# A change to a kernel

A Trainium2 kernel in raw Bass. Each change is traced through the code before it is run; then its result is given, and at the end why.

## The inputs

From the reference program:

~~~python
kernel_name = 'mk_adj_preln_d1_adj_r2_1bf779'
_drawn_inputs = setup_inputs
def setup_inputs(seed: int=0):
    np.random.seed(seed)
    _w = jnp.asarray
    def _rec_inputs():
        import jax
        import jax.numpy as jnp
        _gk = jax.random.key(seed)
        x = 0.0002141 + 1 * jax.random.normal(jax.random.fold_in(_gk, 1), (128, 64, 384), jnp.float32)
        _a = jax.random.bernoulli(jax.random.fold_in(_gk, 2), 0.125, (128, 64, 64))
        _a = jnp.logical_or(_a, jnp.swapaxes(_a, -1, -2))
        _a = jnp.logical_or(_a, jnp.eye(64, dtype=bool))
        adj = _a.astype(jnp.int32)
        return (x, adj)
    x, adj = _rec_inputs()
    def _L0_gnn_setup():
        import jax, jax.numpy as jnp
        import numpy as np
        B, S, HID, DEP, DS, NTYPES = (8, 128, 384, 64, 384, 45)
        NEG = -1000000000.0
        key = jax.random.key(seed)
        ks = jax.random.split(key, 10)
        sc = lambda fan_in: 1.0 / np.sqrt(fan_in)
        return {'h': jax.random.normal(ks[0], (B, S, HID), dtype=jnp.float32), 'dep_type_matrix': jax.random.randint(ks[1], (B, S, S), 0, NTYPES), 'dep_emb_table': jax.random.normal(ks[2], (NTYPES, DEP), dtype=jnp.float32), 'W1_w': jax.random.normal(ks[3], (HID + DEP, DS), dtype=jnp.float32) * sc(HID + DEP), 'W1_b': jnp.zeros((DS,), dtype=jnp.float32), 'W2_w': jax.random.normal(ks[4], (HID + DEP, DS), dtype=jnp.float32) * sc(HID + DEP), 'W2_b': jnp.zeros((DS,), dtype=jnp.float32), 'gcn_w': jax.random.normal(ks[5], (HID, HID), dtype=jnp.float32) * sc(HID), 'gcn_b': jnp.zeros((HID,), dtype=jnp.float32), 'Wo_w': jax.random.normal(ks[6], (DS, HID), dtype=jnp.float32) * sc(DS), 'Wo_b': jnp.zeros((HID,), dtype=jnp.float32)}
    _L0_gnn_all = _L0_gnn_setup()
    _L0_gnn_in = {k: v for k, v in _L0_gnn_all.items() if k in ('dep_emb_table', 'W1_w', 'W1_b', 'W2_w', 'W2_b', 'gcn_w', 'gcn_b', 'Wo_w', 'Wo_b')}
    del _L0_gnn_all
    return {'x': x, 'adj': adj, 'L0_gnn_dep_emb_table': _L0_gnn_in['dep_emb_table'], 'L0_gnn_W1_w': _L0_gnn_in['W1_w'], 'L0_gnn_W1_b': _L0_gnn_in['W1_b'], 'L0_gnn_W2_w': _L0_gnn_in['W2_w'], 'L0_gnn_W2_b': _L0_gnn_in['W2_b'], 'L0_gnn_gcn_w': _L0_gnn_in['gcn_w'], 'L0_gnn_gcn_b': _L0_gnn_in['gcn_b'], 'L0_gnn_Wo_w': _L0_gnn_in['Wo_w'], 'L0_gnn_Wo_b': _L0_gnn_in['Wo_b']}
def setup_inputs(seed=0):
    import zlib
    import numpy as np
    out = dict(_drawn_inputs(seed))
    spreads = {'L0_gnn_W1_b': (0.0, 0.1),
     'L0_gnn_W2_b': (0.0, 0.1),
     'L0_gnn_gcn_b': (0.0, 0.1),
     'L0_gnn_Wo_b': (0.0, 0.1)}
    factors = {}
    for name, (base, spread) in spreads.items():
        noise = np.random.default_rng([zlib.crc32(name.encode()), seed]).standard_normal(out[name].shape)
        drawn = base * np.exp(spread * noise) if base else spread * noise
        out[name] = jnp.asarray(drawn.astype(out[name].dtype))
    for name, factor in factors.items():
        out[name] = (out[name] * factor).astype(out[name].dtype)
    return out
~~~

## The kernel

This version passes the check below. Parts that the changes do not touch are left out, as marked.

~~~python
import concourse.bass as bass
from concourse import mybir
from contextlib import ExitStack
def gnn_layer_program(nc, x, adj, emb, W1, b1, W2, b2, gcn_w, gcn_b, Wo, bo, out):
    f32, f16, i32 = mybir.dt.float32, mybir.dt.float16, mybir.dt.int32
    ALU, ACT, AX = mybir.AluOpType, mybir.ActivationFunctionType, mybir.AxisListType
    P = 128
    GRAPHS, S, D = x.shape
    NT, DE = emb.shape
    DC = D // P
    KT = 4
    GT = P // S
    N = KT * P
    HALF = GRAPHS // GT // 2
    NSUP = GRAPHS * S // N
# ... lines 16 to 18 left out
    H_SCALE = 2.0 ** 10
    W_TOP = 2.0 ** 13
    PROJ = 2.0 ** -18
    A_SCALE = 2.0 ** 14
    Z_DOWN = 2.0 ** -14
    Y_SCALE = H_SCALE * PROJ
# ... lines 25 to 35 left out
    with ctx:
        def sb(name, shape, dt=f32):
            return ctx.enter_context(nc.sbuf_tensor(name, shape, dt))
        def sem(name):
# ... lines 40 to 46 stand in the diff
        bo_all = sb("bo_all", [P, 1, D])
        ident = sb("ident", [P, P])
        ident16 = sb("ident16", [P, P], f16)
        ones = sb("ones", [P, P])
        peak_part = sb("peak_part", [P, DC + 3])
# ... lines 52 to 62 left out
        scale = sb("scale", [P, 3])
# ... lines 64 to 73 left out
        gw_hi = sb("gw_hi", [P, DC, D + 1], f16)
        gw_lo = sb("gw_lo", [P, DC, D + 1], f16)
        wo_hi = sb("wo_hi", [P, DC, D], f16)
        wo_lo = sb("wo_lo", [P, DC, D], f16)
        x_all = sb("x_all", [P, NSUP, KT, D])
# ... lines 79 to 83 left out
        w1_raw, w2_raw, w1T = (x_all[:, NSUP - 4 + n, 0:DC, :] for n in range(3))
# ... lines 85 to 90 stand in the diff
        root_sq = sb("root_sq", [P, KT])[:, :]
# ... lines 92 to 96 left out
        ln_mul = sb("ln_mul", [P, KT])[:, :]
        ln_add = sb("ln_add", [P, KT])[:, :]
        h_tok = sb("h_tok", [P, KT, D])
        h_parts = sb("h_parts", [P, KT, 2, D], f16)
        hT = [sb(f"hT{b}", [P, KT * 2 * DC, P], f16) for b in range(2)]
        hT_parts = [t[:, :, :].rearrange("p (k n c) t -> p k n c t", k=KT, n=2) for t in hT]
        g_parts = sb("g_parts", [P, DC, KT * GT, 2, S], f16)
        hg_hi = sb("hg_hi", [P, KT, D], f16)
        hg_lo = sb("hg_lo", [P, KT, D], f16)
        hg_parts = sb("hg_parts", [P, KT, GT, D], f16)
        row_term = sb("row_term", [P, KT])
# ... lines 108 to 113 left out
        att_parts = sb("att_parts", [P, KT, 2, S], f16)
        attT_parts = sb("attT_parts", [P, KT, GT, S], f16)
        attT_hi = sb("attT_hi", [P, KT, GT, S], f16)
        z_hi = sb("z_hi", [P, DC, N], f16)
        z_lo = sb("z_lo", [P, DC, N], f16)
        norm_scratch = wider(NSUP - 7)
# ... lines 120 to 143 left out
        bank = [ctx.enter_context(nc.psum_tensor(f"bank{i}", [P, 512], f32)) for i in range(8)]
# ... lines 145 to 153 stand in the diff
        GCN_TOP, M_TOP, TYPE_TOP, WO_TOP = range(4)
        score_bank = bank[6][:, :].rearrange("p (k g j) -> p k g j", k=KT, g=GT)
        attT_bank = bank[7][:, :].bitcast(f16)[:, 0:N].rearrange("p (k g i) -> p k g i", k=KT, g=GT)
# ... lines 157 to 159 left out
        names = """score_copied summed masked hg_moved attT_copied attT_cleared ident16_made weighted
# ... lines 161 to 167 stand in the diff
            maxed exp_bias_ready exp_done inverted att_ready attT_done attT_high z_done z_copied z_high
# ... lines 169 to 172 left out
        (score_copied, summed, masked, hg_moved, attT_copied, attT_cleared, ident16_made, weighted,
# ... lines 174 to 180 stand in the diff
         scored, maxed, exp_bias_ready, exp_done, inverted, att_ready, attT_done, attT_high, z_done, z_copied,
# ... lines 182 to 186 left out
        LAST = NSUP - 1
# ... lines 188 to 194 stand in the diff
        @block.sync
        def _(sp):
            def load_x(s):
                sp.dma_start(x_all[:, s, :, :], x_rows[s, :, :, :]).then_inc(x1_loaded if s == 1 else x_loaded, 16)
            def store_out(s):
                sp.wait_ge(o_added, KT * (s + 1))
# ... lines 201 to 206 stand in the diff
            def move_hg(s):
# ... lines 208 to 218 stand in the diff
            sp.dma_start(gcn_raw[:, :, 0:D], gcn_w.rearrange("(c p) e -> p c e", p=P)).then_inc(gcn_loaded, 16)
# ... lines 220 to 249 left out
        def _(pool):
# ... lines 251 to 284 left out
            def main_coefficients(s):
# ... lines 286 to 295 stand in the diff
            pool.wait_ge(ident_made, 1)
            nc.gpsimd.tensor_copy(ident16[:, :], ident[:, :]).then_inc(ident16_made, 1)
# ... lines 298 to 321 left out
            def iteration(s, nxt=True, nxt2=True):
                if nxt:
                    token_low(s + 1)
                add_bias(s - 1)
                if nxt2:
                    main_coefficients(s + 2)
# ... lines 328 to 332 left out
            iteration(LAST, nxt=False, nxt2=False)
# ... lines 334 to 340 stand in the diff
            act.dma_start(w1_dep[0:DE, :], W1[D:D + DE, :]).then_inc(dep_loaded, 16)
            act.wait_ge(ones_made, 1)
            nc.scalar.activation(warm[:, :], ones[:, 0:1], ACT.Exp)
            def normalise(s, tiles=range(KT)):
                if tiles[0] == 0:
                    act.wait_ge(coef_ready, COEF_STEPS * (s + 1))
                    if isinstance(s, int) and s == 2:
                        act.wait_ge(early_t, 2)
# ... lines 349 to 358 stand in the diff
                    act.wait_ge(early_t, s)
                for k in tiles:
                    nc.scalar.activation(h_tok[:, k, :], x_all[:, s, k, :], ACT.Relu, bias=ln_add[:, k:k + 1],
                                         scale=ln_mul[:, k:k + 1]).then_inc(h_ready, 2)
            def early_high_part(s, c):
                act.wait_ge(early_t, s + 1)
                nc.scalar.activation(hT_parts[s][:, :, 0, c, :], early_bank[c], ACT.Relu).then_inc(early_high, 1)
            def gcn_high_part(c):
                act.wait_ge(weight_scales_ready, 1)
# ... lines 368 to 373 stand in the diff
                                     accum_out=peak_part[:, DC + 2:DC + 3]).then_inc(weight_peaks, 1)
            def g_high_part(s, c):
                act.wait_ge(g_done, DC * s + c + 1)
                if c == 0 and (not isinstance(s, int) or s >= 1):
                    act.wait_ge(s_done, s)
                nc.scalar.activation(g_parts[:, c, :, 0, :], g_bank[c], ACT.Identity,
                                     bias=pair_bias[:, c:c + 1], scale=PROJ).then_inc(g_high, 1)
            def g_whole(c):
                nc.scalar.activation(g_bank[c], g_bank[c], ACT.Identity,
                                     bias=pair_bias[:, c:c + 1], scale=PROJ).then_inc(g_copied, 1)
            def z_parts(s, c, z_bank):
                act.wait_ge(z_done, DC * s + c + 1)
                if c == 0 and (not isinstance(s, int) or s >= 1):
                    act.wait_ge(o_done, KT * s)
                nc.scalar.activation(z_hi[:, c, :], z_bank, ACT.Relu,
                                     bias=gcn_bias[:, c:c + 1], scale=Z_DOWN).then_inc(z_high, 1)
                nc.scalar.activation(z_bank, z_bank, ACT.Relu,
# ... lines 391 to 398 stand in the diff
                    act.wait_ge(adj_loaded, 16)
# ... lines 400 to 419 left out
            nc.scalar.activation(p_col[:, :], bank[6][:, DC:2 * DC], ACT.Copy).then_inc(q_copied, 1)
            m_copy(0)
            gcn_norm()
# ... lines 423 to 431 stand in the diff
            types_excess(0)
# ... lines 433 to 438 stand in the diff
                                     scale=scale[:, SC_M:SC_M + 1]).then_inc(m_high, 1)
            nc.scalar.activation(gw_hi[:, :, D], pair_vec[:, 1, :], ACT.Copy,
                                 scale=scale[:, SC_M:SC_M + 1]).then_inc(gw_high, 1)
# ... lines 442 to 457 left out
            def attention_out(s):
                act.wait_ge(attT_done, s)
                if not isinstance(s, int) or s >= 2:
# ... lines 461 to 485 stand in the diff
                        act.wait_ge(summed, GT * s + g)
# ... lines 487 to 510 stand in the diff
            iteration(LAST, nxt2=False)
# ... lines 512 to 515 left out
        def _(dve):
# ... lines 517 to 564 left out
            def magnitude(col, tensor, axis, counted):
                nc.vector.tensor_reduce(peak_part[:, col:col + 1], tensor, axis, ALU.max,
                                        apply_absolute_value=True).then_inc(counted, 1)
# ... lines 568 to 580 left out
            def low_part(low, raw, high, col):
                return nc.vector.scalar_tensor_tensor(low, raw, scale[:, col:col + 1], high,
                                                      ALU.mult, ALU.subtract)
            def hg_low_part(s, k):
# ... lines 585 to 604 stand in the diff
            scales(SC_GCN, SC_GCN + 1, 1)
            nc.vector.tensor_scalar(gcn_bias[:, :], gcn_raw[:, :, D], scale[:, SC_GCN:SC_GCN + 1], Y_SCALE,
                                    ALU.mult, ALU.mult).then_inc(weight_scales_ready, 1)
            statistics(1)
# ... lines 609 to 625 stand in the diff
            scales(SC_M, SC_M + 1, 6)
            dve.wait_ge(pairs_copied, 3)
# ... lines 628 to 650 left out
            def g_low_part(s, c):
                dve.wait_ge(g_copied, DC * s + c + 1)
                nc.vector.tensor_tensor(g_parts[:, c, :, 1, :], g_bank[c], g_parts[:, c, :, 0, :],
                                        ALU.subtract).then_inc(g_split, 1)
# ... lines 655 to 742 left out
            def z_low_part(s, c, z_bank):
                dve.wait_ge(z_copied, DC * s + c + 1)
                nc.vector.tensor_tensor(z_lo[:, c, :], z_bank, z_hi[:, c, :],
                                        ALU.subtract).then_inc(z_split, 1)
            def add_output(s, tiles):
                dve.wait_ge(x_biased, s + 1)
                for k in tiles:
                    dve.wait_ge(o_done, KT * s + k + 1)
                    nc.vector.scalar_tensor_tensor(x_all[:, s, k, :], bank[O_BANK[k]][:, 0:D],
                                                   out_scale[:, 0:1], x_all[:, s, k, :],
# ... lines 753 to 759 stand in the diff
# ... lines 760 to 796 left out
            def first_iteration():
# ... lines 798 to 800 left out
                dve.wait_ge(scale_step, 11)
                nc.vector.tensor_scalar(row_term[:, :], bank[7][:, 0:KT], Y_SCALE, pq_scaled[:, 0:1],
# ... lines 803 to 811 stand in the diff
# ... lines 812 to 819 left out
                for k in range(ACT_TILES, KT):
                    dve.wait_ge(coef_step, 19 + k - ACT_TILES)
                    nc.vector.tensor_scalar(h_parts[:, k, 0, :], h_tok[:, k, :], ln_mul[:, k:k + 1], None,
                                            ALU.mult).then_inc(coef_step, 1)
# ... lines 824 to 830 stand in the diff
                                        ALU.max).then_inc(scale_step, 1)
                scales(SC_WO, SC_WO + 1, 12)
                nc.vector.tensor_scalar(out_half[:, :], unscale[:, SC_GCN:SC_GCN + 1], 1.0 / Y_SCALE, None,
                                        ALU.mult).then_inc(wo_scale_ready, 1)
# ... lines 835 to 856 stand in the diff
                rows_and_low(s, DC)
                masked_scores(s)
                add_output(s - 1, range(2))
# ... lines 860 to 866 stand in the diff
            iteration(LAST, nxt2=False)
# ... lines 868 to 872 left out
        def _(pe):
# ... lines 874 to 883 left out
            def hg_read(tiles):
                pe.wait_ge(hg_split, tiles)
# ... lines 886 to 900 left out
            def peak_to_row(row, column, counted):
                nc.tensor.transpose(row, column, ident[:, :]).then_inc(counted, 1)
            def peak_to_all(wide, col, top, counted):
                pe.wait_ge(top, 1)
                nc.tensor.matmul(wide, ones[0:1, :], peak_one[0:1, col:col + 1], start=True,
                                 stop=True).then_inc(counted, 1)
# ... lines 907 to 922 left out
            for d in range(DC):
# ... lines 924 to 926 left out
                last.then_inc(m_done, 1)
# ... lines 928 to 945 stand in the diff
                        cols = slice(g * S, (g + 1) * S)
# ... lines 947 to 952 left out
            def g_chunk(c, half, before=None):
                split_product(bank[G_BANK[c]][:, :],
                              lambda d: (m_hi[:, d, c * P:(c + 1) * P], m_lo[:, d, c * P:(c + 1) * P]),
                              lambda d: (hT_parts[half][:, :, 0, d, :], hT_parts[half][:, :, 1, d, :]), before).then_inc(g_done, 1)
            pe.wait_ge(m_copied, DC)
            def chunk_ready(s):
                def wait(d):
# ... lines 960 to 963 left out
                    else:
# ... lines 965 to 978 stand in the diff
                hg_read(c + 1)
# ... lines 980 to 985 stand in the diff
# ... lines 986 to 1027 left out
            for k in range(KT):
                last = split_product(bank[7][:, k:k + 1],
                                     lambda d: (hT_parts[0][:, k, 0, d, :], hT_parts[0][:, k, 1, d, :]),
                                     lambda d: (gw_hi[:, d, D:D + 1], gw_lo[:, d, D:D + 1]))
# ... lines 1032 to 1111 stand in the diff
                    if k == DC:
                        hg_read(KT * s + DC)
# ... lines 1114 to 1119 stand in the diff
                    for k in range(KT):
                        if e == 0:
                            pe.wait_ge(o_added, KT * (LAST - 1) + k + 1)
# ... lines 1123 to 1126 left out
                pe.wait_ge(z_split, DC * (LAST + 1))
                for k in range(KT):
                    for e in range(DC):
# ... lines 1130 to 1142 stand in the diff
def kernel(**inputs):
# ... lines 1144 to 1158 left out
~~~

## The check

Each version is built for the chip and then run in the instruction-level simulator with its race detector on. The run must end, and the outputs must be finite and agree with the reference within bounds. A version can fail by a data race, a semaphore race, a deadlock, NaN or inf, wrong values, a read of memory that it has not written, or a refusal by the build. The simulator fills memory that was never written with NaN and refuses most reads of bytes that still belong to an earlier tile. The race detector takes semaphore waits and drains, with what follows from them, as order. Queue order serves between TensorE's matmuls and transposes, except in the row-tile case below; on another engine it does not order a compute instruction's write after an earlier compute instruction's read, whatever the distance. It also counts as data races, when nothing orders them, two engines on one PSUM bank and 32-partition quadrant, reads included; two matmuls from different row tiles of one tiling mode into one bank and quadrant; and two Pool instructions in which different Q7 cores both read or both write the same 16 partitions, the cores being counted from each operand's start partition. A wait on an engine's compute instruction covers its earlier compute instructions. Most reads of SBUF or PSUM bytes last written under another tensor's name are refused, padding included.

## Change 1, to the kernel above

~~~diff
--- before.py
+++ after.py
@@ -40,7 +40,7 @@
             return ctx.enter_context(nc.semaphore(name))
         e_col = sb("e_col", [DE + 1, 1])
         p_col = sb("p_col", [P, DC])
-        pq_part = sb("pq_part", [P, DC])
+        pair_row = sb("pair_row", [1, D + 1])
         pair_vec = sb("pair_vec", [P, 2, DC])
         pq_all = sb("pq_all", [P, 1])
         gcn_raw = sb("gcn_raw", [P, DC, D + 1])
@@ -85,6 +85,8 @@
         w1_dep, w2_dep = (x_all[0:DE + 1, NSUP - 4 + n, DC, :] for n in range(2))
         w2T, m_raw = wider(NSUP - 1), wider(NSUP - 5)
         wo_raw = x_all[:, NSUP - 10, 0:DC, :]
+        first_hg_hi, first_hg_lo = (x_all[:, NSUP - 4 + n, 0:2, :].bitcast(f16).rearrange("p a b -> p (a b)")
+                                    .rearrange("p (k d) -> p k d", k=KT) for n in range(2))
         stats6 = sb("stats6", [P, KT, 6])
         var_d = sb("var_d", [P, KT])[:, :]
         root = sb("root", [P, KT])[:, :]
@@ -145,9 +147,8 @@
         G_BANK, Z_BANK, HG_BANK, O_BANK = (0, 1, 2), (3, 4, 5), (0, 1, 2, 0), (3, 4, 5, 2)
         LAST_Z_BANK = (0, 1, 6)
         EARLY_BANK = (3, 4, 5)
-        FIRST_HG_BANK = (0, 1, 2, 4)
+        EARLY_HG_BANK = (0, 1, 2, 4)
         WARM_UP, KEEP_WARM = 10, 2
-        EARLY_WIDE = 2
         ACT_TILES = 2
         PAIRS, PAIR_PQ, ROW, WIDE, TYPE_ROW = slice(0, DC), DC, slice(P, 2 * P), 2 * P, slice(3 * P, 4 * P)
         WO_ROW, WO_WIDE, WO_BANK = slice(0, P), P, 6
@@ -161,7 +162,7 @@
             att_high w1_loaded w2_loaded dep_loaded gcn_loaded wo_loaded bo_loaded adj_loaded
             adj_rest_loaded gcn_b_loaded x_loaded x1_loaded ident_zeroed e_one e_loaded ident_made ones_made
             w_transposed w_copied pq_projected q_copied m_done m_copied weight_peaks m_peaks
-            gcn_row gcn_top gcn_wide m_norms m_row m_top m_wide type_row wo_row wo_top wo_wide wo_peak wo_scale_ready scale_step weight_scales_ready
+            gcn_row gcn_top gcn_wide m_norms peaks_cleared pair_row_done pair_row_copied h_shared m_row m_top m_wide type_row wo_row wo_top wo_wide wo_peak wo_scale_ready scale_step weight_scales_ready
             m_scale_ready m_high m_split gw_high gw_split gw_vector wo_high wo_split first_rows_done
             top_types top_read types_known early_t early_high early_low coef_step pairs_done pairs_copied consts_made bias_made stats_ready coef_ready h_ready h_split
             hT_landed g_done g_copied g_high g_split hg_done hg_high hg_split s_done scored
@@ -174,7 +175,7 @@
          att_high, w1_loaded, w2_loaded, dep_loaded, gcn_loaded, wo_loaded, bo_loaded, adj_loaded,
          adj_rest_loaded, gcn_b_loaded, x_loaded, x1_loaded, ident_zeroed, e_one, e_loaded, ident_made,
          ones_made, w_transposed, w_copied, pq_projected, q_copied, m_done, m_copied, weight_peaks, m_peaks,
-         gcn_row, gcn_top, gcn_wide, m_norms, m_row, m_top, m_wide, type_row, wo_row, wo_top, wo_wide, wo_peak, wo_scale_ready, scale_step, weight_scales_ready,
+         gcn_row, gcn_top, gcn_wide, m_norms, peaks_cleared, pair_row_done, pair_row_copied, h_shared, m_row, m_top, m_wide, type_row, wo_row, wo_top, wo_wide, wo_peak, wo_scale_ready, scale_step, weight_scales_ready,
          m_scale_ready, m_high, m_split, gw_high, gw_split, gw_vector, wo_high, wo_split, first_rows_done,
          top_types, top_read, types_known, early_t, early_high, early_low, coef_step, pairs_done, pairs_copied, consts_made, bias_made, stats_ready, coef_ready, h_ready, h_split,
          hT_landed, g_done, g_copied, g_high, g_split, hg_done, hg_high, hg_split, s_done,
@@ -188,7 +189,9 @@
         SC_M, SC_WO, SC_GCN = 0, 1, 2
         MOVES = 16 * 2 * GT
         def hg_banks(s):
-            return FIRST_HG_BANK if isinstance(s, int) and s == 0 else HG_BANK
+            return EARLY_HG_BANK if isinstance(s, int) and s < 2 else HG_BANK
+        def hg_pair(s):
+            return (first_hg_hi, first_hg_lo) if isinstance(s, int) and s == 0 else (hg_hi, hg_lo)
         def typed(eng):
             eng.wait_ge(types_known, 1)
             return eng.If(eng.value_load(has_types[0:1, 0:1], min_val=0, max_val=1))
@@ -201,6 +204,8 @@
                 sp.dma_start(out_rows[s, :, :, :], x_all[:, s, :, :]).then_inc(stored, 16)
             def transpose_h(s, half):
                 sp.wait_ge(h_split, s - 1)
+                if s == 2:
+                    sp.wait_ge(h_shared, KT - ACT_TILES)
                 sp.wait_ge(s_done, s - 1)
                 sp.dma_start_transpose(hT[half][:, :, :], h_parts[:, :, :, :].rearrange("p k n d -> p (k n d)"))\
                   .then_inc(hT_landed, 16)
@@ -208,11 +213,13 @@
                 sp.wait_ge(hg_split, KT * (s + 1))
                 if not isinstance(s, int) or s >= 1:
                     sp.wait_ge(z_done, DC * s)
+                high, low = hg_pair(s)
                 for g in range(GT):
                     rows = slice(g * S, (g + 1) * S)
-                    sp.dma_start(hg_parts[0:S, :, g, :], hg_lo[rows, :, :]).then_inc(hg_moved, 16)
-                    sp.dma_start(hg_parts[S:2 * S, :, g, :], hg_hi[rows, :, :]).then_inc(hg_moved, 16)
+                    sp.dma_start(hg_parts[0:S, :, g, :], low[rows, :, :]).then_inc(hg_moved, 16)
+                    sp.dma_start(hg_parts[S:2 * S, :, g, :], high[rows, :, :]).then_inc(hg_moved, 16)
             sp.dma_start(w1_raw, W1[0:D, :].rearrange("(c p) e -> p c e", p=P)).then_inc(w1_loaded, 16)
+            sp.dma_start(w2_raw, W2[0:D, :].rearrange("(c p) e -> p c e", p=P)).then_inc(w2_loaded, 16)
             sp.dma_start(w1_dep[DE:DE + 1, :], b1.rearrange("(o e) -> o e", o=1)).then_inc(dep_loaded, 16)
             sp.dma_start(w2_dep[DE:DE + 1, :], b2.rearrange("(o e) -> o e", o=1)).then_inc(dep_loaded, 16)
             load_x(0)
@@ -286,10 +293,13 @@
                 pool.wait_ge(stats_ready, s + 1)
                 if not isinstance(s, int) or s >= 1:
                     pool.wait_ge(h_ready, 2 * KT * s)
+                if isinstance(s, int) and s == 3:
+                    pool.wait_ge(h_shared, KT - ACT_TILES)
                 coefficients(s, stats6, ln_mul, ln_add, coef_ready)
             pool.dma_start(bo_all[:, 0, :], bo.partition_broadcast(P)).then_inc(bo_loaded, 16)
             for n, value in enumerate(const_values.values()):
                 nc.gpsimd.memset(const_all[:, n, :], value)
+            nc.gpsimd.memset(peak_part[:, :], 0.0).then_inc(peaks_cleared, 1)
             ins = nc.gpsimd.memset(minus_edge[:, :], -float(EDGE))
             ins.then_inc(consts_made, 1)
             pool.wait_ge(consts_made, 1)
@@ -334,7 +344,6 @@
             add_bias(LAST)
         @block.scalar
         def _(act):
-            act.dma_start(w2_raw, W2[0:D, :].rearrange("(c p) e -> p c e", p=P)).then_inc(w2_loaded, 16)
             act.wait_ge(e_one, 1)
             act.dma_start(e_col[0:DE, :], emb[EDGE, :].rearrange("(k o) -> k o", o=1)).then_inc(e_loaded, 16)
             act.dma_start(w2_dep[0:DE, :], W2[D:D + DE, :]).then_inc(dep_loaded, 16)
@@ -349,10 +358,11 @@
                     else:
                         act.wait_ge(h_split, s - 2)
                         act.wait_ge(hT_landed, 16 * (s - 2))
+                shared = isinstance(s, int) and s == 2
                 for k in tiles:
                     for to in (h_tok[:, k, :], h_parts[:, k, 0, :]):
                         nc.scalar.activation(to, x_all[:, s, k, :], ACT.Relu, bias=ln_add[:, k:k + 1],
-                                             scale=ln_mul[:, k:k + 1]).then_inc(h_ready, 1)
+                                             scale=ln_mul[:, k:k + 1]).then_inc(h_ready, KT // ACT_TILES if shared else 1)
             def early_normalise(s, tiles):
                 act.wait_ge(coef_ready, COEF_STEPS * (s + 1))
                 if s:
@@ -368,6 +378,7 @@
                 nc.scalar.activation(gw_hi[:, c, 0:D], gcn_raw[:, c, 0:D], ACT.Copy,
                                      scale=scale[:, SC_GCN:SC_GCN + 1]).then_inc(gw_high, 1)
             def gcn_norm():
+                act.wait_ge(peaks_cleared, 1)
                 act.wait_ge(gcn_loaded, 16)
                 act.wait_ge(gcn_b_loaded, 16)
                 nc.scalar.activation(norm_scratch, gcn_raw[:, :, :], ACT.Abs,
@@ -391,8 +402,13 @@
                                      bias=gcn_bias[:, c:c + 1], scale=Z_DOWN).then_inc(z_copied, 1)
             def hg_high_part(s, k):
                 act.wait_ge(hg_done, KT * s + k + 1)
-                nc.scalar.activation(hg_hi[:, k, :], bank[hg_banks(s)[k]][:, 0:D], ACT.Copy,
+                nc.scalar.activation(hg_pair(s)[0][:, k, :], bank[hg_banks(s)[k]][:, 0:D], ACT.Copy,
                                      scale=PROJ).then_inc(hg_high, 1)
+            def wo_norm():
+                act.wait_ge(wo_loaded, 16)
+                act.wait_ge(m_norms, DC + 1)
+                nc.scalar.activation(norm_scratch[:, :, 0:D], wo_raw[:, :, :], ACT.Abs,
+                                     accum_out=peak_part[:, DC + 1:DC + 2]).then_inc(wo_peak, 1)
             def types_excess(n):
                 if n == 0:
                     act.wait_ge(consts_made, 1)
@@ -423,9 +439,14 @@
             m_norm(0)
             m_copy(1)
             m_norm(1)
-            early_normalise(0, range(EARLY_WIDE, KT))
             m_copy(2)
             m_norm(2)
+            act.wait_ge(pair_row_done, 1)
+            nc.scalar.activation(pair_row[:, :], bank[7][0:1, 0:D + 1], ACT.Copy).then_inc(pair_row_copied, 1)
+            act.wait_ge(pair_row_copied, 1)
+            act.wait_ge(m_norms, DC)
+            nc.scalar.activation(norm_scratch[0:1, 0, 0:D], pair_row[:, 0:D], ACT.Abs,
+                                 accum_out=peak_part[0:1, DC:DC + 1]).then_inc(m_norms, 1)
             for c in range(DC):
                 gcn_high_part(c)
                 early_high_part(0, c)
@@ -433,6 +454,7 @@
             hg_high_part(0, 0)
             types_excess(1)
             hg_high_part(0, 1)
+            wo_norm()
             act.wait_ge(m_scale_ready, 1)
             for c in range(DC):
                 nc.scalar.activation(m_hi[:, c, :], m_raw[:, c, 0:D], ACT.Copy,
@@ -461,25 +483,7 @@
                     act.wait_ge(z_done, DC * (s - 1))
                 nc.scalar.activation(attT_parts[:, :, :, :], attT_bank[:, :, :, :],
                                      ACT.Copy).then_inc(attT_copied, 1)
-            def iteration(s, prev=True, prev2=True, nxt2=True):
-                if prev:
-                    for c in range(0 if prev2 else 1, DC):
-                        g_high_part(s, c)
-                        if c == 1 and prev2:
-                            attention_out(s)
-                        g_whole(c)
-                    if not prev2:
-                        attention_out(s)
-                        act.wait_ge(wo_scale_ready, 1)
-                        nc.scalar.activation(wo_hi[:, :, :], wo_raw[:, :, :], ACT.Copy,
-                                             scale=scale[:, SC_WO:SC_WO + 1]).then_inc(wo_high, 1)
-                        normalise(2, range(0, ACT_TILES))
-                    for c in range(DC):
-                        z_parts(s - 1, c, bank[Z_BANK[c]][:, :])
-                        if c == 0:
-                            act.wait_ge(z_done, DC * s)
-                        hg_high_part(s, c)
-                    hg_high_part(s, DC)
+            def move_scores(s):
                 act.wait_ge(s_done, s + 1)
                 for g in range(GT):
                     if g:
@@ -487,24 +491,55 @@
                     to, at = slice(g * S, (g + 1) * S), slice((1 - g) * S, (2 - g) * S)
                     nc.scalar.activation(score_moved[to, :, :], score_bank[at, :, g, :],
                                          ACT.Copy).then_inc(score_copied, 1)
-                if nxt2 and prev:
-                    normalise(s + 2, range(0, 2))
-                if not prev:
-                    act.wait_ge(wo_loaded, 16)
-                    act.wait_ge(m_norms, DC)
-                    nc.scalar.activation(norm_scratch[:, :, 0:D], wo_raw[:, :, :], ACT.Abs,
-                                         accum_out=peak_part[:, DC + 1:DC + 2]).then_inc(wo_peak, 1)
-                    g_high_part(1, 0)
-                    g_whole(0)
+            def exponentials(s):
                 act.wait_ge(exp_bias_ready, s + 1)
                 for k in range(KT):
                     nc.scalar.activation(scores[:, k, :], scores[:, k, :], ACT.Exp,
                                          bias=exp_bias[:, k:k + 1], scale=exp_scale[:, 0:1],
                                          accum_out=row_sum[:, k:k + 1]).then_inc(exp_done, 1)
-                if nxt2 and prev:
+            def second_round():
+                move_scores(0)
+                hg_high_part(1, 0)
+                normalise(2, range(0, 1))
+                hg_high_part(1, 1)
+                exponentials(0)
+                hg_high_part(1, 2)
+                normalise(2, range(1, ACT_TILES))
+                hg_high_part(1, 3)
+                g_high_part(1, 0)
+                g_whole(0)
+                act.wait_ge(wo_scale_ready, 1)
+                nc.scalar.activation(wo_hi[:, :, :], wo_raw[:, :, :], ACT.Copy,
+                                     scale=scale[:, SC_WO:SC_WO + 1]).then_inc(wo_high, 1)
+                g_high_part(1, 1)
+                attention_out(1)
+                g_whole(1)
+                g_high_part(1, 2)
+                g_whole(2)
+                for c in range(DC):
+                    z_parts(0, c, bank[Z_BANK[c]][:, :])
+                move_scores(1)
+                exponentials(1)
+                normalise(3)
+            def iteration(s, nxt2=True):
+                for c in range(DC):
+                    g_high_part(s, c)
+                    if c == 1:
+                        attention_out(s)
+                    g_whole(c)
+                for c in range(DC):
+                    z_parts(s - 1, c, bank[Z_BANK[c]][:, :])
+                    if c == 0:
+                        act.wait_ge(z_done, DC * s)
+                    hg_high_part(s, c)
+                hg_high_part(s, DC)
+                move_scores(s)
+                if nxt2:
+                    normalise(s + 2, range(0, 2))
+                exponentials(s)
+                if nxt2:
                     normalise(s + 2, range(2, KT))
-            iteration(0, prev=False, prev2=False)
-            iteration(1, prev2=False)
+            second_round()
             with act.Fori(2, LAST - 1) as s:
                 iteration(s)
             iteration(LAST - 1, nxt2=False)
@@ -585,20 +620,19 @@
                 dve.wait_ge(hg_high, KT * s + k + 1)
                 if not isinstance(s, int) or s >= 1:
                     dve.wait_ge(hg_moved, MOVES * s)
-                nc.vector.scalar_tensor_tensor(hg_lo[:, k, :], bank[hg_banks(s)[k]][:, 0:D], PROJ,
-                                               hg_hi[:, k, :], ALU.mult, ALU.subtract).then_inc(hg_split, 1)
+                high, low = hg_pair(s)
+                nc.vector.scalar_tensor_tensor(low[:, k, :], bank[hg_banks(s)[k]][:, 0:D], PROJ,
+                                               high[:, k, :], ALU.mult, ALU.subtract).then_inc(hg_split, 1)
             for c in range(DC):
                 dve.wait_ge(w_transposed, DC + c + 1)
                 nc.vector.tensor_copy(w2T[:, c, 0:D], bank[3 + c][:, 0:D]).then_inc(w_copied, 1)
             statistics(0)
             first_coefficients()
             dve.wait_ge(coef_ready, COEF_STEPS)
-            for k in range(EARLY_WIDE):
+            for k in range(KT):
                 nc.vector.tensor_scalar(h_tok[:, k, :], x_all[:, 0, k, :], ln_mul[:, k:k + 1], ln_add[:, k:k + 1],
                                         ALU.mult, ALU.add).then_inc(h_ready, 2)
             row_top(GCN_TOP, bank[6][0:1, ROW], gcn_row, gcn_top)
-            dve.wait_ge(q_copied, 2)
-            nc.vector.tensor_tensor(pq_part[:, :], w2T[:, :, D], p_col[:, :], ALU.mult).then_inc(q_copied, 1)
             dve.wait_ge(gcn_wide, 1)
             nc.vector.tensor_scalar(peak[:, SC_GCN:SC_GCN + 1], bank[6][:, WIDE:WIDE + 1], TINY, None,
                                     ALU.max).then_inc(scale_step, 1)
@@ -609,17 +643,14 @@
             for c in range(DC):
                 gcn_low_part(c)
                 early_low_part(0, c)
-            dve.wait_ge(pairs_done, 1)
-            nc.vector.tensor_copy(pair_vec[:, 0, :], bank[7][:, PAIRS]).then_inc(pairs_copied, 1)
-            nc.vector.tensor_copy(pq_all[:, :], bank[7][:, PAIR_PQ:PAIR_PQ + 1]).then_inc(pairs_copied, 1)
-            dve.wait_ge(pairs_copied, 1)
-            magnitude(DC, pair_vec[:, 0, :], AX.X, m_peaks)
-            dve.wait_ge(m_norms, DC)
-            dve.wait_ge(m_peaks, 1)
+            dve.wait_ge(m_norms, DC + 1)
             nc.vector.tensor_reduce(peak_row[:, :], peak_part[:, 0:DC + 1], AX.X, ALU.max).then_inc(m_peaks, 1)
             dve.wait_ge(m_copied, DC)
             nc.vector.tensor_copy(pair_vec[:, 1, :], m_raw[:, :, D]).then_inc(pairs_copied, 1)
             row_top(M_TOP, bank[7][0:1, ROW], m_row, m_top)
+            dve.wait_ge(pairs_done, 1)
+            nc.vector.tensor_copy(pair_vec[:, 0, :], bank[6][:, PAIRS]).then_inc(pairs_copied, 1)
+            nc.vector.tensor_copy(pq_all[:, :], bank[6][:, PAIR_PQ:PAIR_PQ + 1]).then_inc(pairs_copied, 1)
             dve.wait_ge(m_wide, 1)
             nc.vector.tensor_scalar(peak[:, SC_M:SC_M + 1], bank[7][:, WIDE:WIDE + 1], TINY, None,
                                     ALU.max).then_inc(scale_step, 1)
@@ -753,7 +784,7 @@
                                                    ALU.mult, ALU.add).then_inc(o_added, 1)
             def rows_and_low(s, k):
                 dve.wait_ge(hg_high, KT * s + k + 1)
-                nc.vector.tensor_scalar(row_term[:, k:k + 1], bank[HG_BANK[k]][:, D:D + 1], Y_SCALE,
+                nc.vector.tensor_scalar(row_term[:, k:k + 1], bank[hg_banks(s)[k]][:, D:D + 1], Y_SCALE,
                                         pq_scaled[:, 0:1], ALU.mult, ALU.add).then_inc(row_ready, 1)
                 hg_low_part(s, k)
             def masked_scores(s):
@@ -803,9 +834,27 @@
                                         ALU.mult, ALU.add).then_inc(row_ready, KT)
                 dve.wait_ge(bias_made, 2)
                 masked_scores(0)
-                g_low_part(1, 0)
+                rows_and_low(1, 0)
+                rows_and_low(1, 1)
                 row_top(WO_TOP, bank[WO_BANK][0:1, WO_ROW], wo_row, wo_top)
                 attention(0, prev=False)
+                rows_and_low(1, 2)
+                output_scale()
+                rows_and_low(1, 3)
+                shared_normalise(2)
+                g_low_part(1, 0)
+                g_low_part(1, 1)
+                attention_high(1, prev2=False)
+                dve.wait_ge(wo_high, 1)
+                low_part(wo_lo[:, :, :], wo_raw[:, :, :], wo_hi[:, :, :], SC_WO).then_inc(wo_split, 1)
+                g_low_part(1, 2)
+                for c in range(DC):
+                    z_low_part(0, c, bank[Z_BANK[c]][:, :])
+                statistics(3)
+                masked_scores(1)
+                add_output(0, range(2))
+                attention(1)
+                add_output(0, range(2, KT))
             def shared_normalise(s):
                 dve.wait_ge(coef_ready, COEF_STEPS * (s + 1))
                 nc.vector.tensor_tensor(first["sum"], stats6[:, :, 1], stats6[:, :, 4], ALU.add).then_inc(coef_step, 1)
@@ -824,7 +873,7 @@
                 for k in range(ACT_TILES, KT):
                     dve.wait_ge(coef_step, 19 + k - ACT_TILES + KT - ACT_TILES)
                     nc.vector.scalar_tensor_tensor(h_parts[:, k, 1, :], h_tok[:, k, :], ln_mul[:, k:k + 1],
-                                                   h_parts[:, k, 0, :], ALU.mult, ALU.subtract).then_inc(h_ready, 2)
+                                                   h_parts[:, k, 0, :], ALU.mult, ALU.subtract).then_inc(h_shared, 1)
             def output_scale():
                 dve.wait_ge(wo_wide, 1)
                 nc.vector.tensor_scalar(peak[:, SC_WO:SC_WO + 1], bank[WO_BANK][:, WO_WIDE:WO_WIDE + 1], TINY, None,
@@ -835,22 +884,13 @@
                 dve.wait_ge(wo_scale_ready, 1)
                 nc.vector.tensor_scalar(out_scale[:, :], out_half[:, :], unscale[:, SC_WO:SC_WO + 1], None,
                                         ALU.mult).then_inc(scale_step, 1)
-            def iteration(s, prev2=True, nxt2=True):
-                if prev2:
-                    g_low_part(s, 0)
-                    attention_high(s)
+            def iteration(s, nxt2=True):
+                g_low_part(s, 0)
+                attention_high(s)
                 g_low_part(s, 1)
-                if not prev2:
-                    output_scale()
                 g_low_part(s, 2)
-                if not prev2:
-                    attention_high(s, prev2)
-                    shared_normalise(2)
                 if nxt2:
                     statistics(s + 2)
-                if not prev2:
-                    dve.wait_ge(wo_high, 1)
-                    low_part(wo_lo[:, :, :], wo_raw[:, :, :], wo_hi[:, :, :], SC_WO).then_inc(wo_split, 1)
                 for c in range(DC):
                     z_low_part(s - 1, c, bank[Z_BANK[c]][:, :])
                     rows_and_low(s, c)
@@ -860,7 +900,6 @@
                 attention(s)
                 add_output(s - 1, range(2, KT))
             first_iteration()
-            iteration(1, prev2=False)
             with dve.Fori(2, LAST - 1) as s:
                 iteration(s)
             iteration(LAST - 1, nxt2=False)
@@ -928,18 +967,12 @@
                 if d == 1:
                     pe.wait_ge(weight_peaks, 1)
                     peak_to_row(bank[6][0:1, ROW], peak_part[:, DC + 2:DC + 3], gcn_row)
-            for e in range(DC):
-                for c in range(DC):
-                    nc.tensor.matmul(bank[7][:, e:e + 1], w2T[:, c, e * P:(e + 1) * P], p_col[:, c:c + 1],
-                                     start=(c == 0), stop=(c == DC - 1))
-                if e == 1:
-                    peak_to_all(bank[6][:, WIDE:WIDE + 1], GCN_TOP, gcn_top, gcn_wide)
+            peak_to_all(bank[6][:, WIDE:WIDE + 1], GCN_TOP, gcn_top, gcn_wide)
+            for c in range(DC):
+                last = nc.tensor.matmul(bank[7][0:1, 0:D + 1], p_col[:, c:c + 1], w2T[:, c, :],
+                                        start=(c == 0), stop=(c == DC - 1))
+            last.then_inc(pair_row_done, 1)
             early_transposes(0)
-            pe.wait_ge(q_copied, 3)
-            for c in range(DC):
-                last = nc.tensor.matmul(bank[7][:, PAIR_PQ:PAIR_PQ + 1], ones[:, :], pq_part[:, c:c + 1],
-                                        start=(c == 0), stop=(c == DC - 1))
-            last.then_inc(pairs_done, 1)
             def scores_of(s, half):
                 for k in range(KT):
                     for g in range(GT):
@@ -965,14 +998,19 @@
                         pe.wait_ge(hT_landed, 16 * (s - 1))
                 return wait
             for k in range(KT):
-                split_product(bank[FIRST_HG_BANK[k]][:, 0:D],
+                split_product(bank[EARLY_HG_BANK[k]][:, 0:D],
                               lambda d: (hT_parts[0][:, k, 0, d, :], hT_parts[0][:, k, 1, d, :]),
                               lambda d: (gw_hi[:, d, 0:D], gw_lo[:, d, 0:D]),
                               chunk_ready(0) if k == 0 else None).then_inc(hg_done, 1)
                 if k == 0:
-                    pe.wait_ge(m_peaks, 2)
-                    pe.wait_ge(pairs_copied, 3)
+                    pe.wait_ge(m_peaks, 1)
+                    pe.wait_ge(pair_row_copied, 1)
                     peak_to_row(bank[7][0:1, ROW], peak_row[:, :], m_row)
+                    for c in range(DC):
+                        nc.tensor.matmul(bank[6][:, c:c + 1], pair_row[0:1, c * P:(c + 1) * P], ones[0:1, 0:1],
+                                         start=True, stop=True)
+                    nc.tensor.matmul(bank[6][:, PAIR_PQ:PAIR_PQ + 1], ones[0:1, :], pair_row[0:1, D:D + 1],
+                                     start=True, stop=True).then_inc(pairs_done, 1)
                 if k == 1:
                     peak_to_all(bank[7][:, WIDE:WIDE + 1], M_TOP, m_top, m_wide)
             for c in range(DC):
@@ -980,6 +1018,7 @@
                 g_chunk(c, 0, (lambda d: pe.wait_ge(m_split, d + 1)) if c == 0 else None)
                 if c == 1:
                     pe.wait_ge(top_read, 3)
+                    pe.wait_ge(pairs_copied, 3)
                     peak_to_row(bank[6][0:1, TYPE_ROW], top_row[:, :], type_row)
             hg_read(KT)
             with typed(pe):
@@ -1032,80 +1071,45 @@
             last.then_inc(first_rows_done, 1)
             pe.wait_ge(g_split, DC)
             scores_of(0, 0)
-            def iteration(s, half, prev2=True, cur=True):
-                def transposed_attention():
-                    pe.wait_ge(att_ready, s)
-                    if prev2:
-                        pe.wait_ge(attT_high, GT * (s - 1))
-                        pe.wait_ge(attT_copied, s - 1)
-                    else:
-                        pe.wait_ge(ident16_made, 1)
+            def transposed_attention(s):
+                pe.wait_ge(att_ready, s)
+                if not isinstance(s, int) or s >= 2:
+                    pe.wait_ge(attT_high, GT * (s - 1))
+                    pe.wait_ge(attT_copied, s - 1)
+                else:
+                    pe.wait_ge(ident16_made, 1)
+                for k in range(KT):
+                    last = nc.tensor.transpose(attT_bank[:, k, :, :], att_parts[:, k, :, :], ident16[:, :])
+                last.then_inc(attT_done, 1)
+            def hg_tile(s, k, half):
+                split_product(bank[hg_banks(s)[k]][:, 0:D + 1],
+                              lambda d: (hT_parts[half][:, k, 0, d, :], hT_parts[half][:, k, 1, d, :]),
+                              lambda d: (gw_hi[:, d, :], gw_lo[:, d, :]),
+                              chunk_ready(1) if isinstance(s, int) and s == 1 and k == 0 else None).then_inc(hg_done, 1)
+            def aggregation(s, z_bank):
+                pe.wait_ge(attT_high, GT * s)
+                pe.wait_ge(attT_copied, s)
+                hg_read(KT * s)
+                pe.wait_ge(hg_moved, MOVES * s)
+                high = hg_pair(s - 1)[0]
+                for c in range(DC):
+                    if not isinstance(s, int) or 2 <= s <= LAST:
+                        pe.wait_ge(o_added, KT * (s - 2) + c + 1)
+                    if isinstance(s, int) and s == 1 and c == 1:
+                        hg_read(2 * KT)
+                    if isinstance(s, int) and s > LAST and c == 2:
+                        pe.wait_ge(score_copied, GT * NSUP)
+                        pe.wait_ge(summed, GT * NSUP)
                     for k in range(KT):
-                        last = nc.tensor.transpose(attT_bank[:, k, :, :], att_parts[:, k, :, :], ident16[:, :])
-                    last.then_inc(attT_done, 1)
-                def hg_tile(k):
-                    if k < DC:
-                        pe.wait_ge(g_split, DC * s + k + 1)
-                    else:
-                        hg_read(KT * s + 1)
-                    split_product(bank[HG_BANK[k]][:, 0:D + 1],
-                                  lambda d: (hT_parts[half][:, k, 0, d, :], hT_parts[half][:, k, 1, d, :]),
-                                  lambda d: (gw_hi[:, d, :], gw_lo[:, d, :])).then_inc(hg_done, 1)
-                def aggregation():
-                    pe.wait_ge(attT_high, GT * s)
-                    pe.wait_ge(attT_copied, s)
-                    hg_read(KT * s)
-                    pe.wait_ge(hg_moved, MOVES * s)
-                    z_bank = Z_BANK if cur else LAST_Z_BANK
-                    for c in range(DC):
-                        if prev2 and cur:
-                            pe.wait_ge(o_added, KT * (s - 2) + c + 1)
-                        if not cur and c == 2:
-                            pe.wait_ge(score_copied, GT * NSUP)
-                            pe.wait_ge(summed, GT * NSUP)
-                        for k in range(KT):
-                            cols = slice(c * P, (c + 1) * P)
-                            nc.tensor.matmul(bank[z_bank[c]][:, k * P:(k + 1) * P], hg_hi[:, k, cols],
-                                             attT_hi[:, k, :, :], start=True, stop=False)
-                            for g in range(GT):
-                                at = k * P + g * S
-                                last = nc.tensor.matmul(bank[z_bank[c]][:, at:at + S], hg_parts[:, k, g, cols],
-                                                        attT_parts[:, k, g, :], start=False, stop=(g == GT - 1))
-                        last.then_inc(z_done, 1)
-                if not cur:
-                    transposed_attention()
-                    aggregation()
-                    return
-                for c in range(DC):
-                    if c == 0:
-                        hg_read(KT * s)
-                    if c == DC - 1 and prev2:
-                        pe.wait_ge(o_added, KT * (s - 1))
-                    g_chunk(c, half, chunk_ready(s) if c == 0 else None)
-                    if c == 1 and prev2:
-                        transposed_attention()
-                    if c == 1 and not prev2:
-                        pe.wait_ge(score_copied, GT)
-                        pe.wait_ge(summed, GT)
-                        pe.wait_ge(wo_peak, 1)
-                        peak_to_row(bank[WO_BANK][0:1, WO_ROW], peak_part[:, DC + 1:DC + 2], wo_row)
-                if not prev2:
-                    peak_to_all(bank[WO_BANK][:, WO_WIDE:WO_WIDE + 1], WO_TOP, wo_top, wo_wide)
-                hg_tile(0)
-                if not prev2:
-                    transposed_attention()
-                    hg_tile(1)
-                aggregation()
-                for k in range(1 if prev2 else 2, KT):
-                    hg_tile(k)
-                pe.wait_ge(g_split, DC * (s + 1))
-                pe.wait_ge(score_copied, GT * s)
-                pe.wait_ge(summed, GT * s)
-                if not prev2:
-                    pe.wait_ge(wo_scale_ready, 1)
-                scores_of(s, half)
-                if not prev2:
-                    pe.wait_ge(wo_split, 1)
+                        cols = slice(c * P, (c + 1) * P)
+                        nc.tensor.matmul(bank[z_bank[c]][:, k * P:(k + 1) * P], high[:, k, cols],
+                                         attT_hi[:, k, :, :], start=True, stop=False)
+                        for g in range(GT):
+                            at = k * P + g * S
+                            last = nc.tensor.matmul(bank[z_bank[c]][:, at:at + S], hg_parts[:, k, g, cols],
+                                                    attT_parts[:, k, g, :], start=False, stop=(g == GT - 1))
+                    last.then_inc(z_done, 1)
+            def output(s):
                 pe.wait_ge(z_split, DC * s)
                 for k in range(KT):
                     rows = slice(k * P, (k + 1) * P)
@@ -1114,6 +1118,49 @@
                     split_product(bank[O_BANK[k]][:, 0:D],
                                   lambda e: (z_hi[:, e, rows], z_lo[:, e, rows]),
                                   lambda e: (wo_hi[:, e, :], wo_lo[:, e, :])).then_inc(o_done, 1)
+            def second_round():
+                for k in range(KT):
+                    hg_tile(1, k, 1)
+                    if k == 1:
+                        pe.wait_ge(score_copied, GT)
+                        pe.wait_ge(summed, GT)
+                        pe.wait_ge(wo_peak, 1)
+                        peak_to_row(bank[WO_BANK][0:1, WO_ROW], peak_part[:, DC + 1:DC + 2], wo_row)
+                    if k == 2:
+                        peak_to_all(bank[WO_BANK][:, WO_WIDE:WO_WIDE + 1], WO_TOP, wo_top, wo_wide)
+                for c in range(DC):
+                    hg_read(KT + c + 1)
+                    g_chunk(c, 1)
+                    if c == 1:
+                        transposed_attention(1)
+                aggregation(1, Z_BANK)
+                pe.wait_ge(g_split, DC * 2)
+                pe.wait_ge(wo_scale_ready, 1)
+                scores_of(1, 1)
+                pe.wait_ge(wo_split, 1)
+                output(1)
+            def iteration(s, half):
+                for c in range(DC):
+                    if c == 0:
+                        hg_read(KT * s)
+                    if c == DC - 1:
+                        pe.wait_ge(o_added, KT * (s - 1))
+                    g_chunk(c, half, chunk_ready(s) if c == 0 else None)
+                    if c == 1:
+                        transposed_attention(s)
+                for k in range(KT):
+                    if k < DC:
+                        pe.wait_ge(g_split, DC * s + k + 1)
+                    else:
+                        hg_read(KT * s + 1)
+                    hg_tile(s, k, half)
+                    if k == 0:
+                        aggregation(s, Z_BANK)
+                pe.wait_ge(g_split, DC * (s + 1))
+                pe.wait_ge(score_copied, GT * s)
+                pe.wait_ge(summed, GT * s)
+                scores_of(s, half)
+                output(s)
             def last_output():
                 for e in range(DC):
                     pe.wait_ge(z_high, DC * LAST + e + 1)
@@ -1130,13 +1177,14 @@
                         last = nc.tensor.matmul(bank[O_BANK[k]][:, 0:D], z_lo[:, e, k * P:(k + 1) * P],
                                                 wo_hi[:, e, :], start=False, stop=(e == DC - 1))
                     last.then_inc(o_done, 1)
-            iteration(1, 1, prev2=False)
+            second_round()
             with pe.Fori(1, LAST // 2) as pair:
                 iteration(2 * pair, 0)
                 iteration(2 * pair + 1, 1)
             iteration(LAST - 1, 0)
             iteration(LAST, 1)
-            iteration(LAST + 1, 0, cur=False)
+            transposed_attention(LAST + 1)
+            aggregation(LAST + 1, LAST_Z_BANK)
             last_output()
 _INS = ['x', 'adj', 'L0_gnn_dep_emb_table', 'L0_gnn_W1_w', 'L0_gnn_W1_b', 'L0_gnn_W2_w', 'L0_gnn_W2_b',
         'L0_gnn_gcn_w', 'L0_gnn_gcn_b', 'L0_gnn_Wo_w', 'L0_gnn_Wo_b']
~~~

### Trace

1. Hunks in order.
- Buffers: `pq_part` out, `pair_row` [1,385] in; `first_hg_hi/lo` are fp16 views of `x_all` slots 12 and 13 (NSUP = 16).
- `hg_banks` gives (0,1,2,4) for s = 0 and 1; `hg_pair` picks the fp16 pair.
- New semaphores: `peaks_cleared`, `pair_row_done`, `pair_row_copied`, `h_shared`.
- SP: `transpose_h` waits on `h_shared`; `move_hg` uses `hg_pair`; the `w2_raw` load moves here from ACT.
- Pool: memset of `peak_part`; an extra wait in `main_coefficients(3)`.
- ACT: `normalise(2)` increments by 2; pair-row copy and norm; `wo_norm` earlier; `second_round` replaces iterations 0 and 1.
- DVE: four early tiles, pairs read from bank 6, hg of s = 1 moved into `first_iteration`.
- PE: pair row in bank 7, columns in bank 6; `second_round`, then a simpler `iteration`.

2. Views. Slot piece `0:2` holds 2·384 fp32 = 1536 fp16 = KT·384, so the rearrange fits. The bytes overlap `w1_raw` and `w2_raw`, but not index 3 (`w1_dep`, `w2_dep`) nor slot 14 (`w1T`). ACT writes the high view after `hg_done`, which PE raises after its weight transposes in program order. DVE writes the low view after `hg_high`. The name stays `x_all`. Open: when x is loaded into slots 12 and 13. Those SP lines (220 to 249) are left out; no printed line puts such a load before `z_done` 3.

3. Pair row. Does PE have `p_col` and column D of `w2T`? `weight_peaks` comes from `gcn_norm`, issued on ACT after the `p_col` copy, and PE waits for it at d == 1; a wait for it covers ACT's earlier compute instructions. The writer of column D is left out. The output [1,385] fits one bank, with `start=(c == 0)`. ACT copies it after `pair_row_done`. It overlaps `ROW` and `WIDE` in bank 7, but `peak_to_row(...m_row)` waits for `pair_row_copied` 1. In between, printed PE work goes to other banks; the body of `early_transposes` is left out.

4. Columns in bank 6. The K = 1 products turn `pair_row[0:1, c*P:(c+1)*P]` into `bank[6][:, c]`, the same sums as the removed e loop, and element D becomes the broadcast in column 3. PE entered after `m_peaks` 1, which DVE raises after its read of the gcn `WIDE` column of bank 6, so that bank is free. `pairs_copied` counts pair_vec 1, pair_vec 0, pq: 3, all on DVE. The `TYPE_ROW` write into bank 6 now waits for 3. No cycle: DVE goes m_peaks, row_top(M_TOP), pairs_done, m_wide; PE goes m_row, pairs_done, then m_wide after m_top.

5. Is column DC of `peak_part` defined on partitions 1 to 127? ACT writes only partition 0; Pool's memset zeroes the rest. ACT waits `peaks_cleared` in `gcn_norm`, ahead of every printed norm. DVE waits `m_norms` 4, made of three m norms and the pair norm. The scratch overwrite has `act.wait_ge(m_norms, DC)`, and `wo_norm` waits for 4.
The peak is now an L1 sum of the pair vector, roughly 100 against some 15 for a row of M by the drawn sizes. The fp16 pair loses about three bits of headroom: m near 3 with a low part near 1e-3, far above fp16's spacing there. Values hold.

6. `h_ready`. For s = 0 DVE gives 4·2 = 8; ACT's s = 1 work waits `early_t` 1 first. For s = 2 ACT gives four increments of 2, reaching 24. DVE's two tiles go to `h_shared` 2. Could Pool's `token_low(2)` wait for a partial count? Its lines are left out. In the passing version ACT and DVE both fed the count from 16 to 24, so only the full 24 could identify the tiles; at 24 ACT has finished. `transpose_h(2)` and `main_coefficients(3)` add `h_shared` 2, covering DVE's part writes and its reads of `ln_mul`. ACT's `normalise(3)` follows `coef_ready` for 3, so it follows DVE's reads of `h_tok` too.

7. Banks in `second_round` on PE. `hg_tile(1,k,1)` writes 0, 1, 2, 4. Banks 0 to 2 held g of s = 0; PE waited `g_split` 3. Bank 4 held hg tile 3 of s = 0 (`hg_read(KT)`) and then the early transpose of s = 1. `chunk_ready(1)` is partly left out, but the product consumes every hT part, whose split reads that bank.
At k = 1 the bank 6 row waits `score_copied` 2 and `summed` 2. g chunks wait `hg_split` 5, 6, 7. Aggregation into 3, 4, 5 waits `hg_read(8)` before c = 1, the bank 4 chunk. `output(1)` uses 3, 4, 5 after `z_split` 3 and bank 2 after `g_split` 6. `scores_of(1,1)` waits `wo_scale_ready`, past DVE's bank 6 read.

8. Deadlock trial. ACT: move_scores(0), hg_high(1,0), tile 0, hg_high(1,1), exponentials(0), hg_high(1,2), tile 1, hg_high(1,3). DVE: masked_scores(0), low 0, low 1, WO row_top, attention(0), low 2, output_scale, low 3. PE: hg0, hg1, WO row, hg2, WO wide after `wo_top`, hg3. Every wait points backward. Low 0 needs `hg_moved` 64, which `move_hg(0)` supplies from `hg_split` 4. Later ACT waits `wo_scale_ready` before `attention_out(1)`; DVE gives it before g_low. `attT_done` follows g chunk 1, which needs `hg_split` 6 only. `normalise(3)` needs statistics(3), issued before `masked_scores(1)`. No cycle among printed lines.

9. hg reuse. s = 0 lives in the views, so ACT may write `hg_hi` for s = 1 before aggregation(1), which reads `hg_pair(0)[0]`. `move_hg(1)` waits `z_done` 3 before overwriting `hg_parts`. At s = 2 ACT waits `z_done` 6 before `hg_hi`, and DVE `hg_moved` 128. In the loop s is symbolic, giving HG_BANK and `hg_hi`. At s = 16 the guard `2 <= s <= LAST` drops the o_added wait and c == 2 waits for 32 on both score counts, as in the removed branch.

10. `row_term[:, 0:1]` is rewritten for s = 1 right after `masked_scores(0)`; DVE queue order does not protect an earlier read. DVE waits `hg_high` 5, which ACT issues after `summed` 1. Whether the reader of `row_term` lies before a later self-wait in `masked_scores` is left out. Its results feed each other (`scored`, `maxed`, the exp bias), and the Trainium skill says a same-engine read after write needs a semaphore, so the chain should carry waits past that read. Not a proven fault.

11. Weighing: no printed access is left without order, and the counts agree. The riskiest new access is PE's read of `first_hg_hi` in slot 12 in aggregation(1), ordered after its writers by `hg_read(KT*s)`; the unseen reload of that slot is the main doubt, then `row_term`. The forecast is a pass.

Verdict before the run: it passes the check (chance of passing: 68 in 100).

### Result

The version passed the check. It also gave the right result on a Trainium2 chip.

## Why change 1 passed

A near version failed with a data race:

~~~text
PsumBankConflict: PSUM bank conflict (core 0): DVE READ(bank0) and the earlier PE WRITE(bank0) both use PSUM bank 0, partitions 0-31, and nothing orders them: the earlier instruction is PE instruction #277 and engine DVE is only synchronized with PE instructions through #268.
Prior Instruction I-2392 :  PE Matmult out=[dt.float32@bank0_set:[[512, 128], [1, 512]]] in=[dt.float16@hT1_set+256:[[3072, 128], [768, 4], [1, 128]], dt.float16@m_lo_set+768:[[1152, 128], [1, 128]]] start_tensor_calc=False stop_tensor_calc=True tile_size=(128, 128) tile_position=(0, 0)  update:S[g_done]++1
[cut]
~~~

From that version to this one:

~~~diff
--- before.py
+++ after.py
@@ -785,5 +785,5 @@
             def rows_and_low(s, k):
                 dve.wait_ge(hg_high, KT * s + k + 1)
-                nc.vector.tensor_scalar(row_term[:, k:k + 1], bank[HG_BANK[k]][:, D:D + 1], Y_SCALE,
+                nc.vector.tensor_scalar(row_term[:, k:k + 1], bank[hg_banks(s)[k]][:, D:D + 1], Y_SCALE,
                                         pq_scaled[:, 0:1], ALU.mult, ALU.add).then_inc(row_ready, 1)
                 hg_low_part(s, k)
~~~

The easiest break is a bank choice: which bank `rows_and_low(1, 3)` reads. `hg_tile(1, 3, 1)` writes `bank[hg_banks(s)[k]]`, which for s = 1 is `EARLY_HG_BANK` (0, 1, 2, 4), so tile 3 and its column D lie in bank 4. `HG_BANK` is (0, 1, 2, 0).

The near version read `bank[HG_BANK[k]][:, D:D + 1]`: right for k = 0 to 2, but bank 0 for k = 3. There `g_chunk(0, 1)` writes after only `hg_read(KT + c + 1)`, that is `hg_split` 5, given by `rows_and_low(1, 0)`. DVE's `hg_high` 8 reaches PE's tile 3, not that chunk.

The message fits: PE #277 reads `hT1_set`, updates `g_done` and writes bank 0, while DVE is synchronized through #268. The message as shown does not name the DVE instruction, but the one line that differs changes the bank read at s = 1 for k = 3 alone, so the read is the k = 3 one. Its value would also have come from the wrong bank (not run apart from the race).

Here `bank[hg_banks(s)[k]][:, D:D + 1]` reads bank 4, and aggregation's `hg_read(2 * KT)` makes PE wait for `hg_split` 8, which DVE raises after that read, before bank 4 is overwritten.

The rule, from the check and the Trainium skill's PSUM page: two engines on one bank and quadrant need an order.

The trace in hindsight. The forecast was right. Step 7 carries most of the weight: its order on bank 4, `hg_read(8)` before c = 1, is the one that matters. But the trace never sets DVE's column D read against the new banks: step 1's DVE list omits that hunk, and step 10 treats `row_term` only as an overwritten buffer. Its riskiest access, `first_hg_hi`, is not where the near version broke.

Steps 2, 3, 6, 7 and 10 leaned on left-out lines (the x reload, the writer of column D, `early_transposes`, `token_low(2)`, `chunk_ready`, `masked_scores`); step 5's magnitudes were estimates. The simulator pass settles the race doubts on the modelled program, and the chip run gave the right result.

To carry over. When a round's tiles move to other PSUM banks through a selector such as `hg_banks(s)`, check every reader of those tiles, single-column reads included, for an index into the old table, and compare the tables at each k where they differ.
